# A change to a kernel

A Trainium2 kernel in Tile. Each change is traced through the code before it is run; then its result is given, and at the end why.

## The kernel

This version passes the check below. Parts that the changes do not touch are left out, as marked.

~~~python
from contextlib import ExitStack
import concourse.bass as bass
import concourse.tile as tile
from concourse import mybir
from concourse.bass import ts
from concourse.masks import make_identity
from concourse._compat import with_exitstack
F32 = mybir.dt.float32
F32R = mybir.dt.float32r
BF16 = mybir.dt.bfloat16
I32 = mybir.dt.int32
AF = mybir.ActivationFunctionType
ALU = mybir.AluOpType
AX = mybir.AxisListType
PSUM = bass.MemoryType.PSUM
P = 128
EPS = 1e-5
NEG = -1e30
HD = 8
HB = 32
SHIFT = 96
EB = 256
# ... lines 23 to 37 left out
):
    nc = tc.nc
    B, T, D = x.shape
    KC = D // P
    TT = T // P
    NT = B * TT
    NH = D // HD
    NSEL = routed.shape[0] // P
    WR = routed.shape[1]
    I = WR // 3 // KC
    IC = I // P
    WS = shared.shape[1]
    IS = WS // 3 // KC
    ISC = IS // P
    G = 4
    NKV = NH // G
    NK = NKV * HD
    NC = NKV // G
    J = 3
    NS = -(-NKV // J)
    KR = SHIFT + 2 * J
    QSCALE = HD**-0.5
    FT = 4
    NTOK = NT * P
    ET = EB // P
    RW = 4
    NBLK = (2 * NTOK - NSEL) // EB + NSEL
    NFULL = 2 * NTOK // EB
    NLIKELY = NBLK - 2
    const = ctx.enter_context(tc.tile_pool(name="const", bufs=1))
    keep = ctx.enter_context(tc.tile_pool(name="keep", bufs=1))
    dram = ctx.enter_context(
        tc.tile_pool(name="dram", bufs=1, space=bass.MemoryType.DRAM)
    )
    small = ctx.enter_context(tc.tile_pool(name="small", bufs=4))
    shared_pool = ctx.enter_context(tc.tile_pool(name="shared", bufs=1))
    ps_mm = ctx.enter_context(tc.tile_pool(name="ps_mm", bufs=5, space=PSUM))
    ps_tp = ctx.enter_context(tc.tile_pool(name="ps_tp", bufs=2, space=PSUM))
    ps_av = ctx.enter_context(tc.tile_pool(name="ps_av", bufs=1, space=PSUM))
    early = ExitStack()
    aconst = early.enter_context(tc.tile_pool(name="aconst", bufs=1))
    work = early.enter_context(tc.tile_pool(name="work", bufs=2))
    xs = keep.tile([P, NT, D], F32, name="xs")
    records = keep.tile([P, NT, 2, RW], I32, name="records")
    rows = dram.tile([NTOK, D], F32, name="rows")
    NSLOT = NSEL * NTOK + (NBLK - NSEL) * EB
    NREG = -(-NSLOT // (16 * EB)) * 16
    slots = dram.tile([NREG * EB, RW], I32, name="slots")
    sums = dram.tile([NTOK + EB, D], F32, name="sums")
    ident = const.tile([P, P], F32, name="ident")
    make_identity(nc, ident)
    def load_x(b):
        nc.sync.dma_start(
            out=xs[:, ts(b, TT), :], in_=x[b].rearrange("(t p) d -> p t d", p=P)
        )
    load_x(0)
    wqkv = aconst.tile([P, KC, D + 2 * NK], F32, name="wqkv")
    for w, lo, n in ((wq, 0, D), (wk, D, NK), (wv, D + NK, NK)):
        nc.scalar.dma_start(
            out=wqkv[:, :, lo : lo + n], in_=w.rearrange("(k p) n -> p k n", p=P)
        )
    ropes = aconst.tile([P, 2, TT, HD], F32, name="ropes")
# ... lines 100 to 102 left out
    wo_sb = aconst.tile([P, KC, D], F32, name="wo_sb")
    nc.scalar.dma_start(out=wo_sb, in_=wo.rearrange("(k p) n -> p k n", p=P))
    bias = aconst.tile([P, D], F32, name="bias")
    nc.scalar.dma_start(out=bias, in_=b_out.partition_broadcast(P))
    wr_sb = const.tile([P, KC, NSEL], F32, name="wr_sb")
    nc.scalar.dma_start(out=wr_sb, in_=wr)
    mask = aconst.tile([P, P], BF16, name="mask")
    nc.gpsimd.memset(mask, 0.0)
    nc.gpsimd.affine_select(
        out=mask,
        in_=mask,
        pattern=[[-1, P]],
        compare_op=ALU.is_ge,
        fill=NEG,
        base=0,
        channel_multiplier=1,
    )
    ident_b = aconst.tile([P, P], BF16, name="ident_b")
    nc.vector.tensor_copy(ident_b, ident)
    ident_r = aconst.tile([P, P], F32R, name="ident_r")
    nc.vector.tensor_copy(ident_r, ident)
    place1 = aconst.tile([P, J, 1], F32, name="place1")
    nc.gpsimd.memset(place1[SHIFT:P], 1.0)
    for sign, base in ((1, 0), (-1, 1)):
        nc.gpsimd.affine_select(
            out=place1[SHIFT:P],
            in_=place1[SHIFT:P],
            pattern=[[-2 * sign, J], [0, 1]],
            compare_op=ALU.is_ge,
            fill=0.0,
            base=base,
            channel_multiplier=sign,
        )
    qAs, ksts, v_aug = {}, {}, {}
    def clear_operands(i):
        qAs[i] = aconst.tile([P, NS * G, T], F32R, name=f"qA_{i}")
        engine = nc.gpsimd if i > 0 else nc.vector
        engine.memset(qAs[i][:, (NS - 1) * G :, :].bitcast(F32), 0.0)
        t = ksts[i] = aconst.tile([P, NKV, T], F32R, name=f"kst_{i}")
        engine.memset(t[0:SHIFT].bitcast(F32), 0.0)
    def set_ones(i):
        t = ksts[i]
        for k0 in range(0, NKV, J):
            n = min(J, NKV - k0)
            nc.scalar.copy(
                t[SHIFT:P, k0 : k0 + n, :], place1[SHIFT:P, 0:n, :].to_broadcast([P - SHIFT, n, T])
            )
    def clear_values(i):
        for tt in range(TT):
            t = v_aug[i * TT + tt] = aconst.tile([P, NKV, 32], F32, name=f"v_aug{i}_{tt}")
            nc.gpsimd.memset(t, 0.0)
            nc.gpsimd.memset(t[:, :, HD : HD + 1], 1.0)
    half = const.tile([P, FT], F32, name="half")
    nc.gpsimd.memset(half, -0.5)
    ws_sb = const.tile([P, WS], F32, name="ws_sb")
    def set_up_router():
        nonlocal order, ones, before, upto, region0, fills, blocks, cum, unused
        order = const.tile([P, NSEL], F32, name="order")
        for e in range(NSEL):
            nc.gpsimd.memset(order[:, e : e + 1], float(NSEL - e))
        ones = const.tile([P, P], BF16, name="ones")
        before = const.tile([P, P], BF16, name="before")
        nc.gpsimd.memset(ones, 1.0)
        nc.gpsimd.affine_select(
            out=before,
            in_=ones,
            pattern=[[1, P]],
            compare_op=ALU.is_gt,
            fill=0.0,
            base=0,
            channel_multiplier=-1,
        )
        upto = const.tile([P, 2 * NSEL, 2 * NSEL], F32, name="upto")
        nc.gpsimd.memset(upto, 1.0)
        nc.gpsimd.affine_select(
            out=upto,
            in_=upto,
            pattern=[[1, 2 * NSEL], [-1, 2 * NSEL]],
            compare_op=ALU.is_ge,
            fill=0.0,
            base=0,
            channel_multiplier=0,
        )
        def counter(name, *pattern, base=0):
            sizes = [n for _, n in pattern]
            i = const.tile([P, *sizes], I32, name=f"{name}_i")
            nc.gpsimd.iota(i, pattern=[*map(list, pattern)], base=base, channel_multiplier=0)
            f = const.tile([P, *sizes], F32, name=name)
            nc.vector.tensor_copy(f, i)
            return f
        region0 = counter("region0", (NTOK, NSEL))
        fills = counter("fills", (-P, 2), (EB, NTOK // EB - 1), base=EB + P)
        blocks = counter("blocks", (1, NBLK - NSEL))
        cum = const.tile([P, NT + 1, NSEL], BF16, name="cum")
        nc.vector.memset(cum[:, 0, :], 0.0)
        unused = aconst.tile([NREG, EB, RW], I32, name="unused")
        nc.gpsimd.memset(unused, 0)
        nc.gpsimd.iota(
            unused[:, :, 1], pattern=[[1, EB]], base=NTOK, channel_multiplier=0
        )
        nc.gpsimd.memset(records, 0)
        nc.gpsimd.iota(
            records[:, :, :, 0], pattern=[[P, NT], [0, 2]], base=0, channel_multiplier=1
        )
        nc.gpsimd.iota(
            records[:, :, :, 1], pattern=[[1, NT], [0, 2]], base=0, channel_multiplier=NT
        )
    order = ones = before = upto = region0 = fills = blocks = cum = unused = None
    def moments(mv, i, src):
        st = small.tile([P, 6], F32, tag="st", name="st")
        nc.vector.bn_stats(st, src)
        nc.vector.bn_aggr(mv[:, i, :], st)
    def rstd(mv, n):
        r = small.tile([P, n], F32, tag=f"rstd{n}", name="r")
        nc.gpsimd.tensor_scalar(r, mv[:, :, 1], EPS, None, ALU.add)
        nc.gpsimd.tensor_tensor(r, r, half[:, 0:n], ALU.pow)
        return r
    def normed(dst, src, mv, r, i):
        nc.vector.tensor_scalar(
            dst, src, mv[:, i, 0:1], r[:, i : i + 1], ALU.subtract, ALU.mult
        )
    timeline = []
    def at(when, step, *args):
        timeline.append((when, len(timeline), step, args))
    held = {}
    def clear_slots():
        nc.scalar.dma_start(out=slots.rearrange("(p r) c -> p r c", r=EB), in_=unused)
    PIECES = 8
    def load_shared(i):
        some = ts(i, WS // PIECES)
        nc.scalar.dma_start(out=ws_sb[:, some], in_=shared[:, some])
    def norm1(b):
        mv = small.tile([P, TT, 2], F32, tag="mv1", name=f"mv1_{b}", bufs=2)
        for tt in range(TT):
            moments(mv, tt, xs[:, b * TT + tt, :])
        held["mv1", b] = mv, rstd(mv, TT)
    def normed1(b):
        mv, r = held.pop(("mv1", b))
        for tt in range(TT):
            xn = work.tile([P, D], F32, tag="xn", name=f"xn{b}_{tt}")
            normed(xn, xs[:, b * TT + tt, :], mv, r, tt)
            held["xn", b, tt] = xn
    def transposed(b, tt):
        xn = held.pop(("xn", b, tt))
        pt = ps_tp.tile([P, KC, P], F32, tag="tp", name=f"pxn{b}_{tt}")
        for k in range(KC):
            nc.tensor.transpose(pt[:, k, :], xn[:, ts(k, P)], ident)
        xnT = work.tile([P, KC, P], F32, tag="xnT", name=f"xnT{b}_{tt}")
        nc.scalar.copy(xnT, pt)
        held["xnT", b, tt] = xnT
    def copier(b):
        return nc.scalar.copy if b < 2 else nc.vector.tensor_copy
    NHK = (D + NK) // HD
    H2 = HD // 2
    def project(b, tt):
        xnT = held.pop(("xnT", b, tt))
        pq = ps_tp.tile([P, D + 2 * NK], F32, tag="tp", name=f"pq{b}_{tt}")
        for k in range(KC):
            nc.tensor.matmul(
                pq,
                lhsT=xnT[:, k, :],
# ... lines 264 to 266 left out
            )
        nc.scalar.copy(
            v_aug[b % 3 * TT + tt][:, :, 0:HD],
            pq[:, D + NK :].rearrange("p (h d) -> p h d", d=HD),
        )
        heads = pq[:, 0 : D + NK].rearrange("p (h d) -> p h d", d=HD)
        ra = work.tile([P, NHK, HD], F32, tag="ra", name=f"ra{b}_{tt}", bufs=1)
        rb = work.tile([P, NHK, HD], F32, tag="rb", name=f"rb{b}_{tt}", bufs=1)
        cos, sin = ropes[:, 0, tt, :], ropes[:, 1, tt, :]
        nc.vector.tensor_tensor(
            ra, heads, cos.unsqueeze(1).to_broadcast([P, NHK, HD]), ALU.mult
        )
        for to, of in ((0, H2), (H2, 0)):
            nc.vector.tensor_tensor(
                rb[:, :, to : to + H2],
                heads[:, :, of : of + H2],
                sin[:, to : to + H2].unsqueeze(1).to_broadcast([P, NHK, H2]),
                ALU.mult,
            )
        full = work.tile([P, NHK, HD], F32, tag="full", name=f"full{b}_{tt}")
        engine = nc.vector if b == 0 and tt > 0 else nc.gpsimd
        engine.tensor_tensor(full, ra, rb, ALU.add)
        qs = work.tile([P, NS * G, J * HB], F32R, tag="qs", name=f"qs{b}_{tt}")
        ks = work.tile([P, NKV * HB], F32R, tag="ks", name=f"ks{b}_{tt}")
        held["qs", b, tt] = full, qs, ks
    def split(b, tt, i):
        full, qs, ks = held["qs", b, tt]
        if i == 0:
            to = ks.rearrange("p (h b a d) -> p h b a d", b=2, a=2, d=HD)
            of = full[:, NH:, :].unsqueeze(2).to_broadcast([P, NKV, 2, HD])
            pairs = [(to[:, :, :, 0, :], to[:, :, :, 1, :], of)]
        else:
            c, b2 = divmod(i - 1, 2)
            n = heads_in(c)
            to = qs[:, ts(c, G), 0 : n * HB].rearrange(
                "p g (j a b d) -> p j g a b d", a=2, b=2, d=HD
            )
            of = full[:, c * J * G : (c * J + n) * G, :].rearrange(
                "p (j g) d -> p j g d", g=G
            )
            pairs = [(to[:, :, :, 0, b2, :], to[:, :, :, 1, b2, :], of)]
        engine = nc.vector if b == 0 and tt > 0 else nc.gpsimd
        for low, high, of in pairs:
            engine.tensor_copy(high, of)
            engine.tensor_tensor(low, of, high, ALU.subtract)
    def heads_in(c):
        return min(J, NKV - c * J)
    def keysT(b, tt):
        ks = held["qs", b, tt][2]
        if tt == 0:
            held["kA", b] = work.tile(
                [SHIFT, NS, T], F32R, tag="kA", name=f"kA{b}", bufs=1
            )
        kA = held["kA", b]
        pt = ps_tp.tile([P, NS, P], F32, tag="tp", name=f"pkT{b}_{tt}")
        for c in range(NS):
            n = heads_in(c) * HB
            nc.tensor.matmul(
                pt[0:n, c, :],
                lhsT=ks[:, c * SHIFT : c * SHIFT + n],
                rhs=ident_r,
                start=True,
                stop=True,
            )
        whole = NKV // J
        copied = copier(b - 1)
        copied(kA[:, 0:whole, ts(tt, P)], pt[0:SHIFT, 0:whole, :])
        if whole < NS:
            copied(kA[0:n, whole, ts(tt, P)], pt[0:n, whole, :])
    def keys_apart(b):
        kA, kst = held.pop(("kA", b)), ksts[b % 3]
        for j in range(J):
            n = len(range(j, NKV, J))
            part = slice(HB * j, HB * j + HB)
            nc.sync.dma_start(
                out=kst[part, j:NKV:J, :].bitcast(F32), in_=kA[part, 0:n, :].bitcast(F32)
            )
    def queriesT(b, tt, c):
        qs = held["qs", b, tt][1]
        n = heads_in(c) * HB
        pt = ps_tp.tile([P, G, P], F32, tag="tp", name=f"pqT{b}_{tt}_{c}")
        for g in range(G):
            nc.tensor.matmul(
                pt[0:n, g, :],
                lhsT=qs[:, c * G + g, 0:n],
                rhs=ident_r,
                start=True,
                stop=True,
            )
        nc.scalar.copy(qAs[b % 3][0:n, ts(c, G), ts(tt, P)], pt[0:n])
    def maxima_of(b, tt):
        width = (tt + 1) * P
        for c in range(NS):
            per = min(512 // width, heads_in(c))
            for k0 in range(0, heads_in(c), per):
                nk = min(per, heads_in(c) - k0)
                ng = 512 // (nk * width)
                for g0 in range(0, G, ng):
                    yield c, c * J + k0, nk, g0, ng
    def maxima(b, tt, c, k0, nk, g0, ng):
        qA, kst = qAs[b % 3], ksts[b % 3]
        if ("nmx", b, tt) not in held:
            held["nmx", b, tt] = small.tile(
                [P, NKV, G], F32, tag="nmx", name=f"nmx{b}_{tt}", bufs=2
            )
        nmx = held["nmx", b, tt]
        width = (tt + 1) * P
        sc = ps_mm.tile([P, ng, nk, width], F32, tag="mm", name="sc")
        for g in range(ng):
            nc.tensor.matmul(
                sc[:, g, :, :],
                lhsT=qA[0:SHIFT, c * G + g0 + g, ts(tt, P)],
                rhs=kst[0:SHIFT, k0 : k0 + nk, 0:width],
                start=True,
                stop=False,
            )
            nc.tensor.matmul(
                sc[:, g, :, width - P :],
                lhsT=ident_b,
                rhs=mask.unsqueeze(1).to_broadcast([P, nk, P]),
                start=False,
                stop=True,
            )
        nc.vector.tensor_reduce(
            nmx[:, k0 : k0 + nk, g0 : g0 + ng].rearrange("p k g -> p g k"),
            sc,
            AX.X,
            ALU.max,
            negate=True,
        )
    def split_shift(b, tt):
        nmx = held.pop(("nmx", b, tt))
        nhl = small.tile([P, NKV, 2, G], F32R, tag="nhl", name=f"nhl{b}_{tt}", bufs=2)
        nc.vector.tensor_copy(nhl[:, :, 1, :], nmx)
        nc.vector.tensor_tensor(nhl[:, :, 0, :], nmx, nhl[:, :, 1, :], ALU.subtract)
        held["nhl", b, tt] = nhl
    def shiftT(b, tt):
        nhl = held.pop(("nhl", b, tt))
        pm = ps_tp.tile([2 * NH, P], F32, tag="tp", name=f"pm{b}_{tt}")
        nc.tensor.matmul(
            pm,
            lhsT=nhl.rearrange("p k a g -> p (k a g)"),
            rhs=ident_r,
            start=True,
            stop=True,
        )
        nm = work.tile([2 * NH, P], F32R, tag="nm", name=f"nm{b}_{tt}")
        nc.vector.tensor_copy(nm, pm)
        for c in range(NS):
            n = 2 * heads_in(c)
            lo = c * J * 2 * G
            nc.sync.dma_start(
                out=qAs[b % 3][SHIFT : SHIFT + n, ts(c, G), ts(tt, P)].bitcast(F32),
                in_=nm[lo : lo + n * G, :].bitcast(F32),
            )
    def weights_of(b, kv, s, t):
        sc = ps_mm.tile([P, G, P], F32, tag="mm", name="scT")
        nc.tensor.matmul(
            sc,
            lhsT=ksts[b % 3][0:KR, kv, ts(s, P)],
            rhs=qAs[b % 3][0:KR, ts(kv // J, G), ts(t, P)],
            start=True,
            stop=True,
        )
        e = work.tile([P, G, P], F32, tag="ex", name="ex", bufs=EX)
        nc.scalar.activation(e, sc, AF.Exp, scale=QSCALE)
        if s == t:
            nc.gpsimd.affine_select(
                out=e,
                in_=e,
                pattern=[[0, G], [1, P]],
                compare_op=ALU.is_ge,
                fill=0.0,
                base=0,
                channel_multiplier=-1,
            )
        held["ex", b, kv, s, t] = e
    def values(b, c, s, t):
        if s == 0:
            held["av", b, c, t] = ps_av.tile([P, 512], F32, tag="av", name=f"av{b}_{c}_{t}")
        av = held["av", b, c, t]
        for j in range(G):
            e = held.pop(("ex", b, c * G + j, s, t))
            nc.tensor.matmul(
                av[32 * j : 32 * j + 32, :],
                lhsT=v_aug[b % 3 * TT + s][:, c * G + j, :],
                rhs=e.rearrange("p g t -> p (g t)"),
                start=(s == 0),
                stop=(s == t),
            )
        if s == t:
            avs = work.tile([P, 512], F32, tag="avs", name="avs")
            copier(b)(avs, held.pop(("av", b, c, t)))
            held["avs", b, c, t] = avs
    def softmaxed(b, c, t):
        avs = held.pop(("avs", b, c, t))
        if c == 0:
            held["cx", b, t] = work.tile([P, D], F32, tag="cx", name=f"cx{b}_{t}", bufs=4)
        cx = held["cx", b, t]
        pt = ps_tp.tile([P, G, G, 32], F32, tag="tp", name="pav")
        for g in range(G):
            nc.tensor.transpose(
                pt[:, g, :, :].rearrange("p j r -> p (j r)"), avs[:, ts(g, P)], ident
            )
        rs = small.tile([P, G, G], F32, tag="rs", name="rs")
        nc.vector.reciprocal(
            rs, pt[:, :, :, HD : HD + 1].rearrange("p g j x -> p g (j x)")
        )
        nc.vector.tensor_tensor(
            cx[:, ts(c, P)].rearrange("p (j g d) -> p g j d", j=G, g=G),
            pt[:, :, :, 0:HD],
            rs.unsqueeze(3).to_broadcast([P, G, G, HD]),
            ALU.mult,
        )
    def contextT(b, t):
        cx = held.pop(("cx", b, t))
        pt = ps_tp.tile([P, KC, P], F32, tag="tp", name=f"pcx{b}_{t}")
        for k in range(KC):
            nc.tensor.transpose(pt[:, k, :], cx[:, ts(k, P)], ident)
        cxT = work.tile([P, KC, P], F32, tag="cxT", name=f"cxT{b}_{t}")
        nc.scalar.copy(cxT, pt)
        held["cxT", b, t] = cxT
    def projected(b, t):
        cxT = held.pop(("cxT", b, t))
        py = ps_tp.tile([P, D], F32, tag="tp", name=f"py{b}_{t}")
        for k in range(KC):
            nc.tensor.matmul(
                py,
                lhsT=cxT[:, k, :],
# ... lines 496 to 499 left out
        if t == 0:
            held["y", b] = (
                work.tile([P, TT, D], F32, tag="y", name=f"y{b}", bufs=1),
                small.tile([P, TT, 2], F32, tag="mvy", name=f"mvy{b}", bufs=2),
# ... lines 504 to 507 left out
    def norm_y(g):
        held["mvy", g] = rstd(held["y", g][1], TT)
    def normed_y(g):
        (y, mvy), r = held["y", g], held.pop(("mvy", g))
        for i in range(TT):
            normed(y[:, i, :], y[:, i, :], mvy, r, i)
    def residual(g, i):
        y, n = held["y", g][0], g * TT + i
        nc.gpsimd.tensor_tensor(xs[:, n, :], xs[:, n, :], y[:, i, :], ALU.add)
    def norm2(g):
        del held["y", g]
        mv2 = small.tile([P, TT, 2], F32, tag="mv2", name=f"mv2_{g}", bufs=2)
        for i in range(TT):
            moments(mv2, i, xs[:, g * TT + i, :])
        held["mv2", g] = mv2, rstd(mv2, TT)
    def normed2(g):
        mv2, r = held.pop(("mv2", g))
        xn = shared_pool.tile([P, TT, D], F32, tag="x2n", name=f"x2n{g}")
        for i in range(TT):
            normed(xn[:, i, :], xs[:, g * TT + i, :], mv2, r, i)
        held["x2n", g] = xn
        nc.sync.dma_start(
            out=rows[g * T : (g + 1) * T, :].rearrange("(t p) d -> p t d", p=P), in_=xn
        )
    def tokensT(g, i):
        if i == 0:
            held["x2T", g] = shared_pool.tile(
                [P, KC, T], F32, tag="x2T", name=f"x2T{g}", bufs=3
            )
        pt = ps_tp.tile([P, KC, P], F32, tag="tp", name=f"px2{g}_{i}")
        for k in range(KC):
            nc.tensor.transpose(pt[:, k, :], held["x2n", g][:, i, ts(k, P)], ident)
        nc.scalar.copy(held["x2T", g][:, :, ts(i, P)], pt)
    def sel(name, n=NSEL):
        return small.tile([P, TT, n] if n else [P, TT], F32, tag=name, name=name, bufs=2)
    def wide(a):
        return a.unsqueeze(2).to_broadcast([P, TT, NSEL])
    def logits(g):
        pl = ps_tp.tile([P, TT, NSEL], F32, tag="tp", name=f"pl{g}")
# ... lines 547 to 556 left out
        nc.scalar.activation(s, pl, AF.Exp, scale=-1.0)
        held["s", g] = s
    def best(s, k):
        m, eq, pr, hot = sel(f"m{k}", 0), sel("eq"), sel("pr", 0), sel(f"hot{k}")
        nc.vector.tensor_reduce(m, s, AX.X, ALU.max)
        nc.vector.tensor_tensor(eq, s, wide(m), ALU.is_equal)
        nc.vector.tensor_tensor(
            eq, eq, order.unsqueeze(1).to_broadcast([P, TT, NSEL]), ALU.mult
        )
        nc.vector.tensor_reduce(pr, eq, AX.X, ALU.max)
        nc.vector.tensor_tensor(hot, eq, wide(pr), ALU.is_equal)
        return m, hot
    def first_choice(g):
        s = held["s", g]
        nc.vector.tensor_scalar_add(s, s, 1.0)
        nc.vector.reciprocal(s, s)
        m1, hot1 = best(s, 1)
        nc.vector.scalar_tensor_tensor(s, hot1, -2.0, s, ALU.mult, ALU.add)
        held["best", g] = m1, hot1
    def second_choice(g):
        m1, hot1 = held.pop(("best", g))
        m2, hot2 = best(held.pop(("s", g)), 2)
        chosen = small.tile([P, TT, NSEL], BF16, tag="chosen", name="chosen", bufs=2)
        nc.vector.tensor_tensor(chosen, hot1, hot2, ALU.add)
        for i in range(TT):
            n = g * TT + i
            nc.vector.tensor_tensor(
                cum[:, n + 1, :], cum[:, n, :], chosen[:, i, :], ALU.add
            )
        held["hot", g] = hot1, hot2, chosen
        held["best", g] = m1, m2
    def shares(g):
        m1, m2 = held.pop(("best", g))
        den = sel("den", 0)
        nc.vector.tensor_tensor(den, m1, m2, ALU.add)
        nc.vector.reciprocal(den, den)
        held["weight", g] = m1, m2, den
    def places(g):
        hot1, hot2, chosen = held.pop(("hot", g))
        place = ps_tp.tile([P, TT, NSEL], F32, tag="tp", name=f"place{g}")
# ... lines 597 to 608 left out
        for k, hot in enumerate((hot1, hot2)):
            to_row = sel("to_row")
            nc.vector.tensor_tensor(to_row, hot, row, ALU.mult)
            to = small.tile([P, TT], I32, tag=f"to{k}", name=f"to{k}", bufs=2)
# ... lines 613 to 637 left out
    def parts(w, ic):
        n = ic * P * KC
        gate, up = (
            w[:, lo : lo + n].rearrange("p (k i) -> p k i", k=KC) for lo in (0, n)
        )
        return gate, up, w[:, 2 * n :].rearrange("p (i d) -> p i d", d=D)
    def gate_up(w, ic, i, xT):
        gate, up, _ = parts(w, ic)
        gu = ps_mm.tile([P, 2, xT.shape[2]], F32, tag="mm", name="gu")
# ... lines 647 to 656 left out
    def down(w, ic, act, t):
        po = ps_mm.tile([P, D], F32, tag="mm", name="po")
        d = parts(w, ic)[2]
        for k in range(ic):
            nc.tensor.matmul(
                po,
                lhsT=act[:, k, ts(t, P)],
                rhs=d[:, k, :],
                start=(k == 0),
                stop=(k == ic - 1),
            )
        return po
    def shared_gate_up(b, i):
        if i == 0:
            held["act", b] = shared_pool.tile([P, ISC, T], F32, tag="sact", name=f"sact{b}")
        x2T = held["x2T", b]
        gu = gate_up(ws_sb, ISC, i, x2T)
        if b == B - 1:
            sg = shared_pool.tile([P, T], F32, tag="th", name="sg", bufs=2)
# ... lines 676 to 678 left out
        th = shared_pool.tile([P, T], F32, tag="th", name="th", bufs=2)
# ... lines 680 to 684 left out
    def shared_down(b, t):
        po = down(ws_sb, ISC, held["act", b], t)
        n = b * TT + t
        if b == B - 1:
            nc.vector.tensor_tensor(acc[:, n, :], po, acc[:, n, :], ALU.add)
            return
        ya = shared_pool.tile([P, D], F32, tag="ya", name=f"ya{b}_{t}", bufs=2)
        nc.vector.tensor_copy(ya, po)
        nc.sync.dma_start(out=of_tiles(n, 1), in_=ya.unsqueeze(1))
    def of_tiles(n, count):
        return sums[0:NTOK, :].rearrange("(p n) d -> p n d", n=NT)[:, n : n + count, :]
    def clear_sums():
        zero = shared_pool.tile([P, D], F32, tag="ya", name="zero", bufs=2)
        nc.gpsimd.memset(zero, 0.0)
        zeros = zero.unsqueeze(1).to_broadcast([P, TT, D])
        nc.scalar.dma_start(out=of_tiles((B - 1) * TT, TT), in_=zeros)
        rest = sums[NTOK : NTOK + EB, :].rearrange("(p n) d -> p n d", p=P)
        nc.scalar.dma_start(out=rest, in_=zeros[:, 0:ET, :])
    def block_table():
        pc = ps_tp.tile([P, NSEL], F32, tag="tp", name="pc")
        nc.tensor.matmul(pc, lhsT=ones, rhs=cum[:, NT, :], start=True, stop=True)
        FB = NTOK // EB - 1
        shape = [P, 2, NSEL, FB]
        more = tables.tile(shape, F32, name="more")
# ... lines 709 to 715 left out
        nb = const.tile([P, kinds], F32, name="nb")
# ... lines 717 to 722 left out
        run = tables.tile([P, kinds, kinds], F32, name="run")
        nc.vector.tensor_tensor(run, upto, nbs, ALU.mult)
        end = const.tile([P, kinds], F32, name="end")
        nc.vector.tensor_reduce(end, run, AX.X, ALU.add)
        lag = const.tile([P, kinds], F32, name="lag")
        nc.vector.tensor_copy(lag, nb)
        for lo, op in ((NSEL - 1, ALU.subtract), (NSEL, ALU.add)):
            some = lag[:, lo : kinds - 1]
            nc.vector.tensor_tensor(some, some, nb[:, 0 : kinds - 1 - lo], op)
        final = const.tile([P, 1], F32, name="final")
        nc.vector.tensor_scalar_add(final, end[:, kinds - 1 :], -1.0)
        block = const.tile([P, NBLK - NSEL], F32, name="block")
        nc.vector.tensor_scalar(block, blocks, final, None, ALU.min)
        shape = [P, NBLK - NSEL, kinds]
        def by_expert(a):
            return a.unsqueeze(1).to_broadcast(shape)
        def by_block(a):
            return a.unsqueeze(2).to_broadcast(shape)
        def summed(name, a):
            t = const.tile([P, NBLK - NSEL], F32, name=name)
            nc.vector.tensor_reduce(t, a, AX.X, ALU.add)
            return t
        past = tables.tile(shape, F32, name="past")
        nc.vector.tensor_tensor(past, by_expert(end), by_block(block), ALU.is_le)
        expert = summed("expert", past)
        over = const.tile([P, NBLK - NSEL], F32, name="over")
# ... lines 749 to 752 left out
        which = const.tile([P, NBLK - NSEL], I32, name="which")
# ... lines 754 to 758 left out
        first = const.tile([P, NBLK - NSEL], I32, name="first")
# ... lines 760 to 762 left out
        empty = const.tile([P, NBLK - NSEL], F32, name="empty")
# ... lines 764 to 770 left out
        used = const.tile([P, 3], I32, name="used")
# ... lines 772 to 774 left out
        seldom = const.tile([P, 2], F32, name="seldom")
# ... lines 776 to 781 left out
    def gathered(dst, src, idx):
        nc.gpsimd.indirect_dma_start(
            out=dst,
            out_offset=None,
            in_=src,
            in_offset=bass.IndirectOffsetOnAxis(ap=idx, axis=0),
        )
    def number(engine, a, b, most):
        return engine.value_load(a[0:1, b : b + 1], min_val=0, max_val=most)
    def fetch_weights(b):
        w = held["w", b] = wpool.tile([P, WR], F32, tag="w", name=f"w{b}")
        if b < NSEL:
            nc.sync.dma_start(out=w, in_=routed[ts(b, P), :])
            return
        e = number(nc.sync, which, b - NSEL, NSEL - 1)
        nc.sync.dma_start(
            out=w.unsqueeze(1),
            in_=routed.rearrange("(e p) w -> p e w", p=P)[:, bass.ds(e, 1), :],
        )
    def fetch_records(b):
        held["of", b] = ffn.tile([P, ET, RW], I32, tag="of", name=f"of{b}", bufs=12)
        if b < NSEL:
            of = slots[b * NTOK : b * NTOK + EB, :]
        else:
            s = number(nc.sync, first, b - NSEL, NSLOT - EB)
            of = slots[bass.ds(s, EB), :]
        order = "(p t) c -> p t c" if b < NFULL else "(t p) c -> p t c"
        nc.sync.dma_start(out=held["of", b], in_=of.rearrange(order, t=ET))
    def fetch_rows(b, tiles):
        for t in tiles:
            xg = ffn.tile([P, D], F32, tag="xg", name=f"xg{b}_{t}", bufs=6 * ET)
            held.setdefault(("xg", b), []).append(xg)
            gathered(xg, rows, held["of", b][:, t, 0:1])
    def turned(xg, b):
        n = len(xg) * P
        pt = ps_tp.tile([P, KC, n], F32, tag="tp", name=f"pxg{b}")
        for t, rows_of in enumerate(xg):
            for k in range(KC):
                nc.tensor.transpose(pt[:, k, ts(t, P)], rows_of[:, ts(k, P)], ident)
        xgT = ffn.tile([P, KC, n], F32, tag=f"xgT{n}", name=f"xgT{b}")
        nc.scalar.copy(xgT, pt)
        return xgT
    def block_gate_up(w, xgT, b):
        n = xgT.shape[2]
        act = ffn.tile([P, IC, n], F32, tag=f"act{n}", name=f"act{b}")
        for i in range(IC):
            gu = gate_up(w, IC, i, xgT)
            sg = ffn.tile([P, n], F32, tag=f"sg{n}", name="sg", bufs=3)
            nc.scalar.activation(sg, gu[:, 0, :], AF.Silu)
            nc.vector.tensor_tensor(act[:, i, :], sg, gu[:, 1, :], ALU.mult)
        return act
    def block_down(w, b, act, of, tiles):
        for i, t in enumerate(tiles):
            po = down(w, IC, act, i)
            y = ffn.tile([P, D], F32, tag="yb", name=f"yb{b}_{t}", bufs=4)
            nc.vector.tensor_scalar(y, po, of[:, t, 2:3].bitcast(F32), None, ALU.mult)
            put = nc.gpsimd.indirect_dma_start(
                out=sums,
                out_offset=bass.IndirectOffsetOnAxis(ap=of[:, t, 1:2], axis=0),
                in_=y,
                in_offset=None,
                compute_op=ALU.add,
            )
            tc.declare_no_dep(put.ins, group=f"sums{b}", reason="rows differ")
            tc.add_to_no_dep_group(f"sums{b}", put.ins)
    def fetch_sums(g):
        nc.sync.dma_start(out=acc[:, ts(g, FT), :], in_=of_tiles(g * FT, FT))
    def span(g, tiles):
        return slice(g * FT + tiles[0], g * FT + tiles[-1] + 1)
    def third_norm(g, tiles):
        n = len(tiles)
        mv3 = small.tile([P, n, 2], F32, tag="mv3", name=f"mv3_{g}", bufs=2)
        for i, j in enumerate(tiles):
            moments(mv3, i, acc[:, g * FT + j, :])
        r = rstd(mv3, n)
        held["norm", g, tiles[0]] = mv3, r
    def scaled(g, tiles):
        mv3, r = held.pop(("norm", g, tiles[0]))
        n = len(tiles)
        mr = small.tile([P, n], F32, tag="mr", name="mr", bufs=2)
        nc.vector.scalar_tensor_tensor(mr, mv3[:, :, 0], -1.0, r, ALU.mult, ALU.mult)
        for i, j in enumerate(tiles):
            a = acc[:, g * FT + j, :]
            nc.scalar.activation(
                a, a, AF.Identity, scale=r[:, i : i + 1], bias=mr[:, i : i + 1]
            )
    def with_residual(g, tiles):
        n = span(g, tiles)
        nc.vector.tensor_tensor(acc[:, n, :], acc[:, n, :], xs[:, n, :], ALU.add)
        nc.sync.dma_start(
            out=out.rearrange("b (t p) d -> p (b t) d", p=P)[:, n, :], in_=acc[:, n, :]
        )
    EX = 9
# ... lines 875 to 878 left out
    for i, a in enumerate((-2.2, -0.93, 0.03)):
        at(a, clear_operands, i)
        at((-1.7, a, a)[i], set_ones, i)
# ... lines 882 to 885 left out
    for tt in range(TT):
        at(-2, transposed, 0, tt)
        at(-1.9, project, 0, tt)
        at(-1.85, split, 0, tt, 0)
        at(-1.84, keysT, 0, tt)
        for c in range(NS):
            at(-1.84 + 0.02 * c, split, 0, tt, 2 * c + 1)
            at(-1.84 + 0.02 * c, split, 0, tt, 2 * c + 2)
            at(-1.83 + 0.02 * c, queriesT, 0, tt, c)
    at(-1.835, keys_apart, 0)
    for b in range(B):
        if b > 0:
            at(b - 2.08, norm1, b)
            at(b - 2.035, normed1, b)
            for tt in range(TT):
# ... lines 901 to 903 left out
                for i in range(1 + 2 * NS):
                    at(a + 0.09 + 0.03 * i, split, b, tt, i)
                at(a + 0.22, keysT, b, tt)
                for c in range(NS):
                    at(a + 0.28 + 0.06 * c, queriesT, b, tt, c)
            at(b - 1.25, keys_apart, b)
        when = b - 0.98
        for tt in range(TT):
            for m in maxima_of(b, tt):
                at(when, maxima, b, tt, *m)
                when += 0.032
            at(when + 0.001, split_shift, b, tt)
            at(when + 0.07, shiftT, b, tt)
        last = b == B - 1
        parts_of = [(c, t) for c in range(NC) for t in range(TT)]
        when, unit = b, 0.98 / (NC * 3 * G)
        if b == 0:
            parts_of.sort(key=lambda part: part[1])
            when, unit = -0.4, 0.04
        for c, t in parts_of:
            if b == 0 and t > 0:
                when = max(when, 0)
            for s in range(t + 1):
                for j in range(G):
                    at(when, weights_of, b, c * G + j, s, t)
                    when += unit
                at(when + 0.05, values, b, c, s, t)
            a = when + (0.1 if last else 0.12)
            at(a, softmaxed, b, c, t)
            if c == NC - 1:
                at(a + 0.05, contextT, b, t)
                at(a + 0.09, projected, b, t)
        a = b + (1.175 if last else 1.24)
        at(a if last else a - 0.04, norm_y, b)
        at(a, normed_y, b)
        for t in range(TT):
            at(a + 0.02 + 0.01 * t, residual, b, t)
        at(a + 0.07, norm2, b)
        at(a + (0.07 if last else 0.125), normed2, b)
        if last:
            for t in range(TT):
# ... lines 945 to 971 left out
    for i in range(ISC):
        a = 0.04 + 0.036 * i if i < ISC - 3 else 0.36 if i < ISC - 1 else 0.43
        at(B + a, shared_gate_up, B - 2, i)
    for t in range(TT):
        at(B + 0.43, shared_down, B - 2, t)
    def free_early():
        nonlocal acc, wpool, ffn, tables
        early.close()
        tables = ctx.enter_context(
            tc.tile_pool(name="tables", bufs=1, reuse_waits="tile")
        )
        late = ctx.enter_context(tc.tile_pool(name="late", bufs=1))
        acc = late.tile([P, NT, D], F32, name="acc")
        wpool = ctx.enter_context(tc.tile_pool(name="wpool", bufs=3, reuse_waits="tile"))
        ffn = ctx.enter_context(tc.tile_pool(name="ffn", bufs=2))
    def make_table():
        nonlocal which, first, used
        which, first, used = block_table()
    acc = wpool = ffn = tables = which = first = used = None
    AHEAD = 2
# ... lines 992 to 999 left out
    PRE = 6
# ... lines 1001 to 1003 left out
        for _, _, step, args in sorted(timeline, key=lambda e: e[:2]):
# ... lines 1005 to 1033 left out
        w, of, now = held.pop(("w", b)), held.pop(("of", b)), xgT
# ... lines 1035 to 1050 left out
    NF = NT // FT
    full, most, rest = (range(n, z) for n, z in ((0, FT), (0, FT - TT), (FT - TT, FT)))
# ... lines 1053 to 1081 left out
def _rope_constants(np, T, dim, theta=10000.0):
    f = np.float32
    inv = (f(1.0) / np.power(f(theta), np.arange(0, dim, 2, dtype=f) / f(dim))).astype(f)
    freqs = np.outer(np.arange(T, dtype=f), inv).astype(f)
    cos, sin = np.cos(freqs), np.sin(freqs)
    both = np.stack([np.concatenate([cos, cos], 1), np.concatenate([-sin, sin], 1)])
    return np.ascontiguousarray(
        both.reshape(2, T // 128, 128, dim).transpose(2, 0, 1, 3).astype(f)
    )
def kernel(**inputs):
# ... lines 1092 to 1094 left out
    def given(name):
        return np.asarray(inputs["L0_" + name])
    def rows_inner(w):
        u, o, i = w.shape
        return np.ascontiguousarray(w.reshape(u, o, i // 128, 128).transpose(0, 3, 2, 1))
    x = given("attn_x")
    D = x.shape[2]
# ... lines 1102 to 1105 left out
    def laid_out(w):
        return rows_inner(w).transpose(1, 0, 2, 3).reshape(128, w.shape[0], -1)
# ... lines 1108 to 1115 left out
    for name, a in arrays.items():
        a = np.ascontiguousarray(a)
        fed[f"in_{name}"] = a
        args.append(
            nc.dram_tensor(
# ... lines 1121 to 1123 left out
    args.append(nc.dram_tensor("out_0", x.shape, F32, kind="ExternalOutput").ap())
# ... lines 1125 to 1128 left out
~~~

## The check

Each version is built for the chip and then run in the instruction-level simulator with its race detector on. The run must end, and the outputs must be finite and agree with the reference within bounds. A version can fail by a data race, a semaphore race, a deadlock, NaN or inf, wrong values, a read of memory that it has not written, or a refusal by the build. The simulator fills memory that was never written with NaN and refuses most reads of bytes that still belong to an earlier tile. Tile gives a tile its slot at its first write; tiles of one tag take their slots in the order in which the code first writes them, while other ready work may be reordered; a deadlock over slots is found when the kernel is built. The race detector takes semaphore waits and drains, with what follows from them, as order. Queue order serves between TensorE's matmuls and transposes, except in the row-tile case below; on another engine it does not order a compute instruction's write after an earlier compute instruction's read, whatever the distance. It also counts as data races, when nothing orders them, two engines on one PSUM bank and 32-partition quadrant, reads included; two matmuls from different row tiles of one tiling mode into one bank and quadrant; and two Pool instructions in which different Q7 cores both read or both write the same 16 partitions, the cores being counted from each operand's start partition. A wait on an engine's compute instruction covers its earlier compute instructions. Most reads of SBUF or PSUM bytes last written under another tensor's name are refused, padding included.

## Change 1, to the kernel above

~~~diff
--- before.py
+++ after.py
@@ -18,7 +18,9 @@
 NEG = -1e30
 HD = 8
 HB = 32
-SHIFT = 96
+RB = 64
+KS = HB + 2
+KR = KS + 2
 EB = 256
 @with_exitstack
 def attn_moe_kernel(
@@ -53,9 +55,8 @@
     NKV = NH // G
     NK = NKV * HD
     NC = NKV // G
-    J = 3
-    NS = -(-NKV // J)
-    KR = SHIFT + 2 * J
+    J = P // RB
+    NS = NKV // J
     QSCALE = HD**-0.5
     FT = 4
     NTOK = NT * P
@@ -121,32 +122,19 @@
     nc.vector.tensor_copy(ident_b, ident)
     ident_r = aconst.tile([P, P], F32R, name="ident_r")
     nc.vector.tensor_copy(ident_r, ident)
-    place1 = aconst.tile([P, J, 1], F32, name="place1")
-    nc.gpsimd.memset(place1[SHIFT:P], 1.0)
-    for sign, base in ((1, 0), (-1, 1)):
-        nc.gpsimd.affine_select(
-            out=place1[SHIFT:P],
-            in_=place1[SHIFT:P],
-            pattern=[[-2 * sign, J], [0, 1]],
-            compare_op=ALU.is_ge,
-            fill=0.0,
-            base=base,
-            channel_multiplier=sign,
-        )
-    qAs, ksts, v_aug = {}, {}, {}
+    NQ = NH * HB
+    qs_of = [aconst.tile([P, NQ + RB - HB], F32R, name=f"qs_{i}") for i in range(TT)]
+    ks_of = [aconst.tile([P, NS, J, RB], F32R, name=f"ks_{i}") for i in range(TT)]
+    qAs, ksts = (
+        [aconst.tile([P, n, T], F32R, name=f"{name}_{i}") for i in range(3)]
+        for name, n in (("qA", NS * G), ("kst", NS))
+    )
+    v_aug = {}
     def clear_operands(i):
-        qAs[i] = aconst.tile([P, NS * G, T], F32R, name=f"qA_{i}")
-        engine = nc.gpsimd if i > 0 else nc.vector
-        engine.memset(qAs[i][:, (NS - 1) * G :, :].bitcast(F32), 0.0)
-        t = ksts[i] = aconst.tile([P, NKV, T], F32R, name=f"kst_{i}")
-        engine.memset(t[0:SHIFT].bitcast(F32), 0.0)
-    def set_ones(i):
-        t = ksts[i]
-        for k0 in range(0, NKV, J):
-            n = min(J, NKV - k0)
-            nc.scalar.copy(
-                t[SHIFT:P, k0 : k0 + n, :], place1[SHIFT:P, 0:n, :].to_broadcast([P - SHIFT, n, T])
-            )
+        ks, qs = ks_of[i].bitcast(F32), qs_of[i].bitcast(F32)
+        nc.gpsimd.memset(ks[:, :, :, HB:], 0.0)
+        nc.gpsimd.memset(ks[:, :, :, KS:KR], 1.0)
+        nc.vector.memset(qs[:, NQ:], 0.0)
     def clear_values(i):
         for tt in range(TT):
             t = v_aug[i * TT + tt] = aconst.tile([P, NKV, 32], F32, name=f"v_aug{i}_{tt}")
@@ -286,117 +274,89 @@
         full = work.tile([P, NHK, HD], F32, tag="full", name=f"full{b}_{tt}")
         engine = nc.vector if b == 0 and tt > 0 else nc.gpsimd
         engine.tensor_tensor(full, ra, rb, ALU.add)
-        qs = work.tile([P, NS * G, J * HB], F32R, tag="qs", name=f"qs{b}_{tt}")
-        ks = work.tile([P, NKV * HB], F32R, tag="ks", name=f"ks{b}_{tt}")
-        held["qs", b, tt] = full, qs, ks
+        held["qs", b, tt] = full
     def split(b, tt, i):
-        full, qs, ks = held["qs", b, tt]
+        full = held["qs", b, tt]
         if i == 0:
-            to = ks.rearrange("p (h b a d) -> p h b a d", b=2, a=2, d=HD)
+            to = ks_of[tt][:, :, :, 0:HB].rearrange(
+                "p c j (b a d) -> p (c j) b a d", b=2, a=2, d=HD
+            )
             of = full[:, NH:, :].unsqueeze(2).to_broadcast([P, NKV, 2, HD])
             pairs = [(to[:, :, :, 0, :], to[:, :, :, 1, :], of)]
         else:
             c, b2 = divmod(i - 1, 2)
-            n = heads_in(c)
-            to = qs[:, ts(c, G), 0 : n * HB].rearrange(
-                "p g (j a b d) -> p j g a b d", a=2, b=2, d=HD
-            )
-            of = full[:, c * J * G : (c * J + n) * G, :].rearrange(
-                "p (j g) d -> p j g d", g=G
-            )
+            to = qs_of[tt][:, 0:NQ].rearrange(
+                "p (q g j e a b d) -> p q e j g a b d", g=G, j=J, e=2, a=2, b=2, d=HD
+            )[:, c // 2, c % 2]
+            of = full[:, ts(c, J * G), :].rearrange("p (j g) d -> p j g d", g=G)
             pairs = [(to[:, :, :, 0, b2, :], to[:, :, :, 1, b2, :], of)]
         engine = nc.vector if b == 0 and tt > 0 else nc.gpsimd
         for low, high, of in pairs:
             engine.tensor_copy(high, of)
             engine.tensor_tensor(low, of, high, ALU.subtract)
-    def heads_in(c):
-        return min(J, NKV - c * J)
     def keysT(b, tt):
-        ks = held["qs", b, tt][2]
-        if tt == 0:
-            held["kA", b] = work.tile(
-                [SHIFT, NS, T], F32R, tag="kA", name=f"kA{b}", bufs=1
-            )
-        kA = held["kA", b]
+        ks = ks_of[tt]
         pt = ps_tp.tile([P, NS, P], F32, tag="tp", name=f"pkT{b}_{tt}")
         for c in range(NS):
-            n = heads_in(c) * HB
             nc.tensor.matmul(
-                pt[0:n, c, :],
-                lhsT=ks[:, c * SHIFT : c * SHIFT + n],
+                pt[:, c, :],
+                lhsT=ks[:, c].rearrange("p j r -> p (j r)"),
                 rhs=ident_r,
                 start=True,
                 stop=True,
             )
-        whole = NKV // J
-        copied = copier(b - 1)
-        copied(kA[:, 0:whole, ts(tt, P)], pt[0:SHIFT, 0:whole, :])
-        if whole < NS:
-            copied(kA[0:n, whole, ts(tt, P)], pt[0:n, whole, :])
-    def keys_apart(b):
-        kA, kst = held.pop(("kA", b)), ksts[b % 3]
-        for j in range(J):
-            n = len(range(j, NKV, J))
-            part = slice(HB * j, HB * j + HB)
-            nc.sync.dma_start(
-                out=kst[part, j:NKV:J, :].bitcast(F32), in_=kA[part, 0:n, :].bitcast(F32)
-            )
+        copier(b - 1)(ksts[b % 3][:, :, ts(tt, P)], pt)
     def queriesT(b, tt, c):
-        qs = held["qs", b, tt][1]
-        n = heads_in(c) * HB
+        qs = qs_of[tt]
         pt = ps_tp.tile([P, G, P], F32, tag="tp", name=f"pqT{b}_{tt}_{c}")
         for g in range(G):
+            lo = ((c // 2 * G + g) * 2 * J + c % 2) * HB
             nc.tensor.matmul(
-                pt[0:n, g, :],
-                lhsT=qs[:, c * G + g, 0:n],
+                pt[:, g, :],
+                lhsT=qs[:, lo : lo + P],
                 rhs=ident_r,
                 start=True,
                 stop=True,
             )
-        nc.scalar.copy(qAs[b % 3][0:n, ts(c, G), ts(tt, P)], pt[0:n])
-    def maxima_of(b, tt):
-        width = (tt + 1) * P
-        for c in range(NS):
-            per = min(512 // width, heads_in(c))
-            for k0 in range(0, heads_in(c), per):
-                nk = min(per, heads_in(c) - k0)
-                ng = 512 // (nk * width)
-                for g0 in range(0, G, ng):
-                    yield c, c * J + k0, nk, g0, ng
-    def maxima(b, tt, c, k0, nk, g0, ng):
+        nc.scalar.copy(qAs[b % 3][:, ts(c, G), ts(tt, P)], pt)
+    def half_of(j, rows):
+        return slice(j * RB, j * RB + rows)
+    def maxima_of(tt):
+        ng = 512 // ((tt + 1) * P)
+        return [(c, g0, ng) for c in range(NS) for g0 in range(0, G, ng)]
+    def maxima(b, tt, c, g0, ng):
         qA, kst = qAs[b % 3], ksts[b % 3]
         if ("nmx", b, tt) not in held:
             held["nmx", b, tt] = small.tile(
-                [P, NKV, G], F32, tag="nmx", name=f"nmx{b}_{tt}", bufs=2
+                [P, J, NS, G], F32, tag="nmx", name=f"nmx{b}_{tt}", bufs=2
             )
         nmx = held["nmx", b, tt]
         width = (tt + 1) * P
-        sc = ps_mm.tile([P, ng, nk, width], F32, tag="mm", name="sc")
+        sc = [ps_mm.tile([P, ng, width], F32, tag="mm", name="sc") for j in range(J)]
         for g in range(ng):
+            for j in range(J):
+                nc.tensor.matmul(
+                    sc[j][:, g, :],
+                    lhsT=qA[half_of(j, KS), c * G + g0 + g, ts(tt, P)],
+                    rhs=kst[half_of(j, KS), c, 0:width],
+                    start=(g == 0),
+                    stop=False,
+                )
+        for j in range(J):
             nc.tensor.matmul(
-                sc[:, g, :, :],
-                lhsT=qA[0:SHIFT, c * G + g0 + g, ts(tt, P)],
-                rhs=kst[0:SHIFT, k0 : k0 + nk, 0:width],
-                start=True,
-                stop=False,
-            )
-            nc.tensor.matmul(
-                sc[:, g, :, width - P :],
+                sc[j][:, :, width - P :],
                 lhsT=ident_b,
-                rhs=mask.unsqueeze(1).to_broadcast([P, nk, P]),
+                rhs=mask.unsqueeze(1).to_broadcast([P, ng, P]),
                 start=False,
                 stop=True,
             )
-        nc.vector.tensor_reduce(
-            nmx[:, k0 : k0 + nk, g0 : g0 + ng].rearrange("p k g -> p g k"),
-            sc,
-            AX.X,
-            ALU.max,
-            negate=True,
-        )
+            nc.vector.tensor_reduce(
+                nmx[:, j, c, g0 : g0 + ng], sc[j], AX.X, ALU.max, negate=True
+            )
     def split_shift(b, tt):
         nmx = held.pop(("nmx", b, tt))
-        nhl = small.tile([P, NKV, 2, G], F32R, tag="nhl", name=f"nhl{b}_{tt}", bufs=2)
+        nhl = small.tile([P, J, 2, NS * G], F32R, tag="nhl", name=f"nhl{b}_{tt}", bufs=2)
+        nmx = nmx.rearrange("p j c g -> p j (c g)")
         nc.vector.tensor_copy(nhl[:, :, 1, :], nmx)
         nc.vector.tensor_tensor(nhl[:, :, 0, :], nmx, nhl[:, :, 1, :], ALU.subtract)
         held["nhl", b, tt] = nhl
@@ -405,42 +365,42 @@
         pm = ps_tp.tile([2 * NH, P], F32, tag="tp", name=f"pm{b}_{tt}")
         nc.tensor.matmul(
             pm,
-            lhsT=nhl.rearrange("p k a g -> p (k a g)"),
+            lhsT=nhl.rearrange("p j a n -> p (j a n)"),
             rhs=ident_r,
             start=True,
             stop=True,
         )
         nm = work.tile([2 * NH, P], F32R, tag="nm", name=f"nm{b}_{tt}")
         nc.vector.tensor_copy(nm, pm)
-        for c in range(NS):
-            n = 2 * heads_in(c)
-            lo = c * J * 2 * G
+        for j in range(J):
             nc.sync.dma_start(
-                out=qAs[b % 3][SHIFT : SHIFT + n, ts(c, G), ts(tt, P)].bitcast(F32),
-                in_=nm[lo : lo + n * G, :].bitcast(F32),
-            )
-    def weights_of(b, kv, s, t):
-        sc = ps_mm.tile([P, G, P], F32, tag="mm", name="scT")
-        nc.tensor.matmul(
-            sc,
-            lhsT=ksts[b % 3][0:KR, kv, ts(s, P)],
-            rhs=qAs[b % 3][0:KR, ts(kv // J, G), ts(t, P)],
-            start=True,
-            stop=True,
-        )
-        e = work.tile([P, G, P], F32, tag="ex", name="ex", bufs=EX)
-        nc.scalar.activation(e, sc, AF.Exp, scale=QSCALE)
-        if s == t:
-            nc.gpsimd.affine_select(
-                out=e,
-                in_=e,
-                pattern=[[0, G], [1, P]],
-                compare_op=ALU.is_ge,
-                fill=0.0,
-                base=0,
-                channel_multiplier=-1,
-            )
-        held["ex", b, kv, s, t] = e
+                out=qAs[b % 3][j * RB + KS : j * RB + KR, :, ts(tt, P)].bitcast(F32),
+                in_=nm[ts(j, 2 * NS * G), :].bitcast(F32),
+            )
+    def weights_of(b, c, s, t):
+        sc = [ps_mm.tile([P, G, P], F32, tag="mm", name="scT") for j in range(J)]
+        for j in range(J):
+            nc.tensor.matmul(
+                sc[j],
+                lhsT=ksts[b % 3][half_of(j, KR), c, ts(s, P)],
+                rhs=qAs[b % 3][half_of(j, KR), ts(c, G), ts(t, P)],
+                start=True,
+                stop=True,
+            )
+        for j in range(J):
+            e = work.tile([P, G, P], F32, tag="ex", name="ex", bufs=EX)
+            nc.scalar.activation(e, sc[j], AF.Exp, scale=QSCALE)
+            if s == t:
+                nc.gpsimd.affine_select(
+                    out=e,
+                    in_=e,
+                    pattern=[[0, G], [1, P]],
+                    compare_op=ALU.is_ge,
+                    fill=0.0,
+                    base=0,
+                    channel_multiplier=-1,
+                )
+            held["ex", b, c * J + j, s, t] = e
     def values(b, c, s, t):
         if s == 0:
             held["av", b, c, t] = ps_av.tile([P, 512], F32, tag="av", name=f"av{b}_{c}_{t}")
@@ -876,9 +836,9 @@
     at(0.7, clear_sums)
     for i in range(PIECES):
         at(-0.3 + 0.19 * i, load_shared, i)
-    for i, a in enumerate((-2.2, -0.93, 0.03)):
-        at(a, clear_operands, i)
-        at((-1.7, a, a)[i], set_ones, i)
+    for i in range(TT):
+        at(-2.2, clear_operands, i)
+    for i in range(3):
         at((-1.97, -0.96, 0.02)[i], clear_values, i)
     at(0.5, set_up_router)
     at(-2.3, norm1, 0)
@@ -892,7 +852,6 @@
             at(-1.84 + 0.02 * c, split, 0, tt, 2 * c + 1)
             at(-1.84 + 0.02 * c, split, 0, tt, 2 * c + 2)
             at(-1.83 + 0.02 * c, queriesT, 0, tt, c)
-    at(-1.835, keys_apart, 0)
     for b in range(B):
         if b > 0:
             at(b - 2.08, norm1, b)
@@ -902,16 +861,15 @@
                 at(a, transposed, b, tt)
                 at(a + 0.05, project, b, tt)
                 for i in range(1 + 2 * NS):
-                    at(a + 0.09 + 0.03 * i, split, b, tt, i)
+                    at(a + 0.09 + 0.024 * i, split, b, tt, i)
                 at(a + 0.22, keysT, b, tt)
                 for c in range(NS):
-                    at(a + 0.28 + 0.06 * c, queriesT, b, tt, c)
-            at(b - 1.25, keys_apart, b)
+                    at(a + 0.28 + 0.045 * c, queriesT, b, tt, c)
         when = b - 0.98
         for tt in range(TT):
-            for m in maxima_of(b, tt):
+            for m in maxima_of(tt):
                 at(when, maxima, b, tt, *m)
-                when += 0.032
+                when += 0.07
             at(when + 0.001, split_shift, b, tt)
             at(when + 0.07, shiftT, b, tt)
         last = b == B - 1
@@ -924,9 +882,9 @@
             if b == 0 and t > 0:
                 when = max(when, 0)
             for s in range(t + 1):
-                for j in range(G):
-                    at(when, weights_of, b, c * G + j, s, t)
-                    when += unit
+                for j in range(0, G, J):
+                    at(when, weights_of, b, (c * G + j) // J, s, t)
+                    when += J * unit
                 at(when + 0.05, values, b, c, s, t)
             a = when + (0.1 if last else 0.12)
             at(a, softmaxed, b, c, t)
~~~

### Trace

1. The hunks, in order.
- Constants: `SHIFT` goes; `RB = 64`, `KS = 34`, `KR = 36`.
- `J = P // RB`, `NS = NKV // J`.
- `place1` and `set_ones` go. `qs_of`, `ks_of`, `qAs`, `ksts` become `aconst` tiles; `clear_operands` now sets parts of `ks_of[i]` and `qs_of[i]`.
- `project` drops tags `qs`, `ks`; `split` writes `ks_of[tt]`, `qs_of[tt]`.
- `keysT` copies straight into `ksts`; `kA`, `keys_apart` go.
- `queriesT` reads `qs[:, lo : lo + P]`.
- `maxima`: two `mm` tiles, row tiles at partitions 0 and 64; `nmx`, `nhl` reshaped.
- `shiftT`: two DMAs into `qAs` rows `j*RB+KS : j*RB+KR`.
- `weights_of`: two `mm` tiles, two `ex` tiles.
- Timeline hunks: new times; the calls to `set_ones` and `keys_apart` go.

2. Sizes. The inputs are not printed. `pq` is `[P, D + 2*NK]` fp32 with NK = D/4, so 1.5·D ≤ 512; `cx[:, ts(c, P)]` needs D = 128·NC. D = 256 fits: NH = 32, NKV = 8, NC = 2. `unit = 0.98 / (NC * 3 * G)` has three (s, t) pairs, so TT = 2, T = 256. After the change J = 2, NS = 4, NQ = 1024, and `qs_of` is 1056 columns wide.

3. Space per partition. Before: `qA` 12 KiB and `kst` 8 KiB, three each, 60 KiB; `qs` 2×4608 B, `ks` 2×1024 B, `kA` 3072 B, 14336 B in all. After: 16 KiB and 4 KiB, three each, 60 KiB; `qs_of` 2×4224 B and `ks_of` 2×2048 B, 12544 B in all. The total shrinks.

4. Keys. Is every column that `keysT` reads written? `ks_of` is [P, 4, 2, 64]. `memset(ks[:, :, :, HB:], 0.0)` writes 32:64, `memset(ks[:, :, :, KS:KR], 1.0)` writes 34:36, both at -2.2. `split` with i = 0 writes 0:32 at -1.85; `(c j)` merges since the strides are 128 and 64. `keysT` runs at -1.84. `pt` is 4×128 fp32, one bank. `kst` rows per half: 0:32 key, 32:34 zero, 34:36 one. All written, so this closes.

5. Query layout. `"p (q g j e a b d)"` gives column = 512q + 128g + 64j + 32e + (0..31), with q = c//2 and e = c%2. `split` for c, over b2 = 0 and 1, writes only the 32-column blocks of its own (q, e). `lo = ((c // 2 * G + g) * 2 * J + c % 2) * HB` = 512q + 128g + 32e.
- c = 0, g = 0: window 0:128. Columns 0:32 and 64:96 are heads j = 0, 1; columns 32:64 and 96:128 are e = 1, the blocks of c = 1.
- c = 1, g = 3: window 416:544; columns 512:544 belong to c = 2.
- c = 2, g = 0: window 512:640, with blocks of c = 3.
- c = 3, g = 3: window 928:1056; the tail 1024:1056 is covered by `nc.vector.memset(qs[:, NQ:], 0.0)`.
The wanted heads land on rows 0:32 and 64:96, matching `half_of`. Each window also reads blocks that another c writes.

6. Who writes those other blocks before the first read? For batch 0 the unchanged lines are `at(-1.84 + 0.02 * c, split, ...)` and `at(-1.83 + 0.02 * c, queriesT, 0, tt, c)`. The sorted order: split c = 0 at -1.84, queriesT c = 0 at -1.83, split c = 1 at -1.82, queriesT c = 1 at -1.81, split c = 2 at -1.80. At -1.83 `qs_of[0]` has been written only at the e = 0, q = 0 blocks and at 1024:1056. `clear_operands` does not touch 0:1024. So the first matmul of `queriesT(0, 0, 0)` reads columns 32:64 and 96:128, which nothing has written. The later `split` write is traced after this read, so Tile orders it after; no schedule fills the bytes first. Before the change the read was `qs[:, c * G + g, 0:n]`, exactly the part written for that c. This is a read of never-written SBUF, on every schedule.

7. Would the unwritten bytes be harmless if the read were let through? They hold NaN. Column m of `lhsT` becomes row m of `pt`, so rows 32:64 and 96:128 are NaN, and `nc.scalar.copy(qAs[...], pt)` now copies all 128 rows. `maxima` contracts over `half_of(j, KS)`, rows 0:34 and 64:98. Rows 32, 33 of `qA` meet the zero rows of `kst`, and NaN times zero is NaN. `shiftT` overwrites only rows 34:36 and 98:100, so `weights_of`, over 36 rows, takes NaN from rows 32, 33 as well. Batch 0's scores and output would be NaN. The values do not stay out of the result.

8. Batches above 0. Splits run at a + 0.09 + 0.024i, the last at a + 0.282; `queriesT` c = 0 at a + 0.28 needs splits 1 to 4, done by a + 0.186; c = 1 at a + 0.325 follows all. Extra columns are finite here. The line setting `a` is left out.

9. `maxima`, PSUM. tt = 0: ng = 4, width 128; tt = 1: ng = 2, width 256; each `sc[j]` is 512 fp32, one bank. The Trainium skill, "PSUM — Partial Sum Buffer", states that a first matmul clears the bits of the whole bank on the quadrants written, and that a matmul without the flag overwrites where the bit is clear. `start=(g == 0)` clears once; g ≥ 1 overwrites disjoint columns; the mask matmul adds on set bits. The same page warns that different row tiles must not write one bank together; `sc = [ps_mm.tile(...) for j in range(J)]` gives each row tile its own. A reused slot is released only after its reader. Two live tiles fit `bufs=5`.

10. Operand legality. `lhsT` and `rhs` both start at partition 0 or 64, with 34 or 36 rows. The Trainium skill, "TensorE: Matmul & The Clock Gate", allows tile positions at 0/32/64/96 that match the operands' start. On float32r operands in a row tile the Trainium skill does not say, so a refusal there stays possible but unsupported.

11. Shifts. `nhl` is [P, 2, 2, 16], 64 columns = `2 * NH`. `nm[ts(j, 32)]` is ordered (a, c·G+g); the destination is 2 partitions × 16 × 128, 4096 elements on each side. `nmx[:, j, c, g]` matches head c·J + j, which `of = full[:, ts(c, J * G), :]` places in half j. Consistent.

12. `ex` slots. Four tiles per s, `values` 0.05 later; the next pair comes at +0 and the one after at about +0.08, so six are live against `EX = 9`. Keys `c * J + j` run over kv 0 to 7 as `values` pops them. No slot cycle.

13. Weighing. Steps 3, 4, 8, 9, 11 and 12 close. Step 6 is certain and early: the first `queriesT` matmul of batch 0 reads `qs_of[0]` columns never written, a fault the check lists by name. The NaN of step 7 follows from it and comes later; it is the reported failure only if the read is not itself flagged. A build refusal from step 10 is only possible. The forecast is a failure by the read of unwritten memory, with NaN second.

Verdict before the run: it reads memory that it has not written, or goes out of bounds (chance of passing: 3 in 100).

### Result

The version read memory that it had not written, or went out of bounds.

~~~text
RuntimeError: Attempt to read data for sbuf tensor qs_0_123 (id: 17) accessed memory that's partially uninitialized
~~~

## Trying a fix

Step 6 already found this fault: the message's `qs_0_123` is `qs_of[0]`, part-written when batch 0's first `queriesT` reads columns 32:64 and 96:128. A repair must give 0:1024 finite contents beforehand; widening the clear also serves c = 1, `qs_of[1]` and rows 32:34 of step 7.

~~~diff
--- before.py
+++ after.py
@@ -135,5 +135,5 @@
         nc.gpsimd.memset(ks[:, :, :, HB:], 0.0)
         nc.gpsimd.memset(ks[:, :, :, KS:KR], 1.0)
-        nc.vector.memset(qs[:, NQ:], 0.0)
+        nc.vector.memset(qs[:, :], 0.0)
     def clear_values(i):
         for tt in range(TT):
~~~

Both query tiles are wholly written at -2.2, before any `split` or `queriesT`, so every 128-column window reads zeros or finite values, and its spare rows meet zero key rows or are overwritten by the shift. No space is added, and later splits are ordered after the clear. The remaining risk lies in faults hidden so far: the full-height mask matmul following half-height row tiles in one bank, or slot order. Neither looks likely, so a pass is expected. Chance of passing: 82 in 100.

The patched version passed the check.

The run confirms that clearing the whole of both query tiles removes the refused read and that outputs agree; the patched version was not run on a chip. The patch cures the fault and keeps the rest of the change; it only widens the clear of each query tile. "A repair must give 0:1024 finite contents beforehand" is too strong: each read needs only the columns of its own window written before it, and splits retimed to run before those reads would also do. "its spare rows meet zero key rows or are overwritten" misses rows 36:64 and 100:128, which no product reads.

## Why change 1 failed

The rule is that every byte of a plain matmul's operand has to be written before the read, even where its product is discarded or multiplied by zero. It comes from the check's refusal of unwritten memory. Before the change `qs[:, c * G + g, 0:n]` protected the same `at` lines, since it read only the part written for that c.

On a chip (not run), finite leftovers are cancelled by those zeros; leftover NaN or inf would spoil batch 0.

The trace in hindsight. Step 6 decided it, using the windows of step 5; both hold.

Step 2 rested on inference: D = 128·NC holds for any multiple of 128, and 1.5·D ≤ 512 also admits 128, so D = 256 was a guess, which no run settled. The fault holds at either size. Step 8 rested on the left-out line that sets `a`, and said so.

The doubt of step 10 is settled for the build: it accepted float32r operands in row tiles at partitions 0 and 64. The patched version keeps the lines of steps 4, 9, 11 and 12 and passed, so no fault showed there in the simulator. The NaN of step 7 was not run, since the read was refused first.

To carry over. When a change widens a matmul operand to a window that overlaps blocks written by other steps, list each window's columns. Then check in the sorted timeline of the first batch that every block, including the overhang of the last window, is written before the read.
